# A change to a kernel

A Trainium2 kernel in Tile for eight cores. Each change is traced through the code before it is run; then its result is given, and at the end why.

## The inputs

From the reference program:

~~~python
kernel_name = 'mk_recurrent_d1_jaxref_r4_5c5fb3'
~~~

The reference program's inputs, by name, type and shape, before any split over the cores:

~~~text
L0_attn_x: bfloat16 [32, 512, 256]
L0_attn_x_proj_w: bfloat16 [64, 256]
L0_attn_dt_proj_w: bfloat16 [256, 32]
L0_attn_dt_proj_b: bfloat16 [256]
L0_attn_A_log: bfloat16 [256, 16]
L0_attn_D: bfloat16 [256]
L0_attn_x_proj_b_w: bfloat16 [64, 256]
L0_attn_dt_proj_b_w: bfloat16 [256, 32]
L0_attn_dt_proj_b_b: bfloat16 [256]
L0_attn_A_b_log: bfloat16 [256, 16]
L0_attn_D_b: bfloat16 [256]
L0_ffn_Wp1: bfloat16 [256, 128]
L0_ffn_bp1: bfloat16 [128]
L0_ffn_Wp2: bfloat16 [128, 8]
L0_ffn_bp2: bfloat16 [8]
L0_ffn_W1: bfloat16 [8, 256, 512]
L0_ffn_b1: bfloat16 [8, 512]
L0_ffn_W2: bfloat16 [8, 512, 256]
L0_ffn_b2: bfloat16 [8, 256]
L0_ffn_Wo: bfloat16 [256, 256]
L0_ffn_bo: bfloat16 [256]
~~~

## The kernel

This version passes the check below.

~~~python
import concourse.bass as bass
import concourse.tile as tile
from concourse import mybir
from concourse.kernels.custom_comms.mesh import tile_mesh_allgather_device
F32 = mybir.dt.float32
BF = mybir.dt.bfloat16
ACTF = mybir.ActivationFunctionType
ALU = mybir.AluOpType
ET = mybir.EngineType
NB, L, DI, NS, R = 4, 512, 256, 16, 32
P = "L0_attn_"
Q = "L0_ffn_"
LA = 11
def input_shard_spec():
    return {"L0_attn_x": (("core_a", "core_b", "hbm"), None, None)}
def is_b(b, k, s):
    if b == 0 and k == 0 and s < 2:
        return False
    if b == NB - 1 and k == 1 and s >= NS - 3:
        return False
    return s % 3 != 0
def kernel(tc, ins, outs):
    nc = tc.nc
    x_in, out = ins[P + "x"], outs[0]
    V, S, G, T, SY = nc.vector, nc.scalar, nc.gpsimd, nc.tensor, nc.sync
    from contextlib import ExitStack
    with ExitStack() as st:
        cst = st.enter_context(tc.sbuf_pool(name="cst", bufs=1))
        wk = st.enter_context(tc.sbuf_pool(name="wk", bufs=2))
        hp = st.enter_context(tc.sbuf_pool(name="hp", bufs=5))
        dgp = st.enter_context(tc.sbuf_pool(name="dgp", bufs=4))
        drp = st.enter_context(tc.tile_pool(name="drp", bufs=1, space=bass.MemoryType.DRAM))
        bxp = st.enter_context(tc.psum_pool(name="bxp", bufs=2))
        yp = st.enter_context(tc.psum_pool(name="yp", bufs=1))
        mp = st.enter_context(tc.psum_pool(name="mp", bufs=2))
        st.enter_context(tc.manual_schedule(engines={ET.PE, ET.Activation, ET.DVE, ET.Pool}))
        def ps(shape, dt=F32):
            return mp.tile(shape, dt, name="m", tag="m")
        xs = [cst.tile([128, 4, DI], BF, name="x%d" % b) for b in range(NB)]
        def ldx(b):
            SY.dma_start(out=xs[b][:], in_=x_in[b, :, :].rearrange("(j p) d -> p j d", p=128))
        xl = cst.tile([4, DI], BF, name="xl")
        pw = cst.tile([64, 2, DI], BF, name="pw")
        dtw = cst.tile([128, 2, 2, R], BF, name="dtw")
        al = cst.tile([128, 2, 2, NS], BF, name="al")
        dsm = cst.tile([128, 2, 2, 2], BF, name="dsm")
        wp1 = cst.tile([128, 2, 128], BF, name="wp1")
        wp2 = cst.tile([128, 8], BF, name="wp2")
        bp1 = cst.tile([128, 1], BF, name="bp1")
        bp2 = cst.tile([1, 8], BF, name="bp2")
        wo = cst.tile([128, 2, DI], BF, name="wo")
        bo = cst.tile([1, DI], BF, name="bo")
        ldx(0)
        S.dma_start(out=xl[:], in_=x_in[:, L - 1, :])
        names = (("dt_proj_w", "A_log", "D", "dt_proj_b"), ("dt_proj_b_w", "A_b_log", "D_b", "dt_proj_b_b"))
        S.dma_start(out=pw[:, 0, :], in_=ins[P + "x_proj_w"][:, :])
        SY.dma_start(out=dtw[:, :, 0, :], in_=ins[P + names[0][0]][:, :].rearrange("(h p) r -> p h r", p=128))
        S.dma_start(out=pw[:, 1, :], in_=ins[P + "x_proj_b_w"][:, :])
        SY.dma_start(out=dtw[:, :, 1, :], in_=ins[P + names[1][0]][:, :].rearrange("(h p) r -> p h r", p=128))
        S.dma_start(out=wp1[:], in_=ins[Q + "Wp1"][:, :].rearrange("(h p) d -> p h d", p=128))
        SY.dma_start(out=bp1[:], in_=ins[Q + "bp1"][:].unsqueeze(1))
        for k, (a, b_, c, d_) in enumerate(names):
            SY.dma_start(out=dsm[:, 1, k, :], in_=ins[P + d_][:].rearrange("(h p) -> p h", p=128))
        for k, (a, b_, c, d_) in enumerate(names):
            SY.dma_start(out=al[:, :, k, :], in_=ins[P + b_][:, :].rearrange("(h p) r -> p h r", p=128))
        SY.dma_start(out=wp2[:], in_=ins[Q + "Wp2"][:, :])
        SY.dma_start(out=bp2[:], in_=ins[Q + "bp2"][:].unsqueeze(0))
        for k, (a, b_, c, d_) in enumerate(names):
            SY.dma_start(out=dsm[:, 0, k, :], in_=ins[P + c][:].rearrange("(h p) -> p h", p=128))
        for b in range(1, NB):
            ldx(b)
        SY.dma_start(out=wo[:], in_=ins[Q + "Wo"][:, :].rearrange("(h p) d -> p h d", p=128))
        SY.dma_start(out=bo[:], in_=ins[Q + "bo"][:].unsqueeze(0))
        zt = wk.tile([128, 4, 512], BF, name="h1", bufs=1)
        G.memset(zt[:], 0.0)
        img = [drp.tile([16, 65536], BF, name="img%d" % k) for k in range(2)]
        for k in (1, 0):
            for q in range(4):
                SY.dma_start(out=img[k][q * 4:q * 4 + 4, :].rearrange("c (p f) -> p c f", p=128), in_=zt[:])
        ones = cst.tile([128, 128], BF, name="ones")
        ident = cst.tile([128, 128], BF, name="ident")
        identf = cst.tile([128, 128], F32, name="identf")
        mhalf = cst.tile([128, 4], F32, name="mhalf")
        mvx = cst.tile([128, NB + 1, 4, 2], F32, name="mvx")
        rsx = cst.tile([128, NB + 1, 4], F32, name="rsx")
        pre = cst.tile([128, 1], F32, name="pre")
        V.memset(ones[:], 1.0)
        V.memset(mhalf[:], -0.5)
        V.memset(mvx[:], 1.0)
        S.activation(pre[:], mhalf[:, 0:1], ACTF.Gelu)
        G.affine_select(out=ident[:], in_=ones[:], pattern=[[1, 128]], compare_op=ALU.is_equal, fill=0.0, base=0, channel_multiplier=-1)
        G.tensor_copy(identf[:], ident[:])
        at = [cst.tile([128, 1025], BF, name="a%d" % i) for i in range(LA)]
        for t in at:
            G.memset(t[:, 0:1025:512], 0.0)
        def stats(b, js):
            bs = [wk.tile([128, 6], F32, name="bs", bufs=6) for _ in js]
            for q, j in zip(bs, js):
                V.bn_stats(q[:], xs[b][:, j, :])
            for q, j in zip(bs, js):
                V.bn_aggr(mvx[:, b, j, :], q[:])
        def rstd(b, n=4):
            v = wk.tile([128, 4], F32, name="ve")
            V.tensor_scalar(v[:, 0:n], mvx[:, b, 0:n, 1], 1e-5, None, ALU.add)
            G.tensor_tensor(rsx[:, b, 0:n], v[:, 0:n], mhalf[:, 0:n], ALU.pow)
        xn = {}
        def norm(b, j):
            if j == 0:
                xn[b] = wk.tile([128, 4, DI], BF, name="xn", tag="t2", bufs=3)
            V.tensor_scalar(xn[b][:, j, :], xs[b][:, j, :], mvx[:, b, j, 0:1], rsx[:, b, j:j + 1], ALU.subtract, ALU.mult)
        xnT = [cst.tile([128, 2, 512], BF, name="xnT%d" % b) for b in range(NB)]
        def tpose_pe(b):
            m = ps([128, 2, 4, 128], BF)
            for j in range(4):
                for h in range(2):
                    T.transpose(m[:, h, j, :], xn[b][:, j, h * 128:h * 128 + 128], ident[:])
            return m[:].rearrange("p h j t -> p h (j t)")
        Wd = [[cst.tile([128, 2, DI], BF, name="Wd%d%d" % (k, q)) for q in range(2)] for k in range(2)]
        pbT = cst.tile([128, 2, 64], BF, name="pbT")
        BC = [cst.tile([128, 4, 64], BF, name="BC%d" % b) for b in range(NB)]
        de = [[cst.tile([128, 2, 512], F32, name="de%d%d" % (b, k)) for k in range(2)] for b in range(NB)]
        uT = [[cst.tile([128, 4, DI], BF, name="uT%d%d" % (b, k)) for k in range(2)] for b in range(NB)]
        CTd = [drp.tile([32, 512], BF, name="CTd%d" % b) for b in range(NB)]
        dsf = cst.tile([128, 2, 2, 2], F32, name="dsf")
        gt = [cst.tile([128, 4, DI], BF, name="gt%d" % b) for b in range(NB)]
        def bc_pe(b):
            m = ps([128, 4, 64])
            for j in range(4):
                for h in range(2):
                    T.matmul(m[:, j, :], xnT[b][:, h, j * 128:j * 128 + 128], pbT[:, h, :], start=(h == 0), stop=(h == 1))
            return m
        def sp_pe(b, k, h):
            m = ps([128, 512])
            sp_mm(m[:], b, k, h)
            return m
        def sp_mm(o, b, k, h):
            for q in range(2):
                for hi in range(2):
                    T.matmul(o, Wd[k][q][:, hi, h * 128:h * 128 + 128], xnT[b][:, hi, :], start=(q == 0 and hi == 0), stop=(q == 1 and hi == 1))
        def sp_act(m, b, k, h):
            S.activation(de[b][k][:, h, :], m[:], ACTF.Softplus, bias=dsf[:, 1, k, h:h + 1])
        def utr_pe(u):
            m = ps([128, 2, 4, 128], BF)
            for h in range(2):
                for j in range(4):
                    T.transpose(m[:, h, j, :], u[:, h, j * 128:j * 128 + 128], ident[:])
            return m
        def ut_out(b, k):
            return uT[b][k][:].rearrange("p j (h d) -> p h j d", h=2)
        def ct_pe(b):
            m = ps([32, 512])
            for h in range(2):
                T.matmul(m[:], pbT[:, h, 32:64], xnT[b][:, h, :], start=(h == 0), stop=(h == 1))
            return m
        def ct_act(m, b, eng=None):
            ct = wk.tile([32, 512], BF, name="ct")
            if eng is None:
                S.activation(ct[:], m[:], ACTF.Copy)
            else:
                eng.tensor_copy(ct[:], m[:])
            SY.dma_start(out=CTd[b][:], in_=ct[:])
        def warm(n):
            m = ps([128, 128])
            for j in range(n):
                T.matmul(m[:], ones[:], ones[:], start=(j == 0), stop=(j == n - 1))
        LR = NB
        bsl = wk.tile([128, 6], F32, name="bs", bufs=6)
        V.bn_stats(bsl[:4], xl[:])
        V.bn_aggr(mvx[:4, LR, 0, :], bsl[:4])
        rstd(LR, 1)
        bs0 = [wk.tile([128, 6], F32, name="bs", bufs=6) for _ in range(4)]
        V.bn_stats(bs0[0][:], xs[0][:, 0, :])
        V.bn_stats(bs0[1][:], xs[0][:, 1, :])
        xln = cst.tile([4, DI], F32, name="xln")
        V.tensor_scalar(xln[:], xl[:], mvx[:4, LR, 0, 0:1], rsx[:4, LR, 0:1], ALU.subtract, ALU.mult)
        V.bn_stats(bs0[2][:], xs[0][:, 2, :])
        V.bn_stats(bs0[3][:], xs[0][:, 3, :])
        for j in range(4):
            V.bn_aggr(mvx[:, 0, j, :], bs0[j][:])
        rstd(0)
        def preload(fn):
            S.activation(pre[:], mhalf[:, 0:1], fn)
        warm(36)
        wp1f = cst.tile([128, 2, 128], F32, name="wp1f")
        bp1f = cst.tile([128, 1], F32, name="bp1f")
        mp_ = ps([128, 2, 2, 32], BF)
        for h in range(2):
            for k in range(2):
                T.transpose(mp_[:, h, k, :], pw[32:64, k, h * 128:h * 128 + 128], ident[32:64, 32:64], tile_position=(32, 0))
        m = ps([128, 2, 4])
        for h in range(2):
            T.transpose(m[:, h, :], xln[:, h * 128:h * 128 + 128], identf[:4, :4])
        xlT = cst.tile([128, 2, 4], F32, name="xlT")
        V.tensor_copy(xlT[:], m[:])
        for h in range(2):
            S.activation(pbT[:].rearrange("p h (q k s) -> p h k q s", q=2, k=2)[:, h], mp_[:, h].rearrange("p k (q s) -> p k q s", q=2), ACTF.Copy)
        S.activation(wp1f[:], wp1[:], ACTF.Copy)
        S.activation(bp1f[:], bp1[:], ACTF.Copy)
        warm(4)
        m = ps([32, 2, 2, 128], BF)
        for k in range(2):
            for h in range(2):
                T.transpose(m[:, k, h, :], dtw[:, h, k, :], ident[:])
        dtwT = cst.tile([32, 2, DI], BF, name="dtwT")
        S.activation(dtwT[:].rearrange("p k (h d) -> p k h d", h=2), m[:], ACTF.Copy)
        m = ps([128, 4])
        for h in range(2):
            T.matmul(m[:], wp1f[:, h, :], xlT[:, h, :], start=(h == 0), stop=(h == 1))
        gl = cst.tile([128, 4], F32, name="gl")
        S.activation(gl[:], m[:], ACTF.Gelu, bias=bp1f[:, 0:1])
        preload(ACTF.Softplus)
        mw = bxp.tile([128, 2, 512], F32, name="bx")
        for k in range(2):
            for hi in range(2):
                T.matmul(mw[:, k, hi * DI:hi * DI + DI], pw[0:32, k, hi * 128:hi * 128 + 128], dtwT[:, k, :], start=(hi == 0), stop=(hi == 1))
            S.activation(Wd[k][0][:].rearrange("p a d -> p (a d)"), mw[:, k, :], ACTF.Copy)
        G.tensor_copy(dsf[:, 1], dsm[:, 1])
        for j in range(4):
            norm(0, j)
        V.tensor_tensor(Wd[0][1][:].rearrange("p a d -> p (a d)"), mw[:, 0, :], Wd[0][0][:].rearrange("p a d -> p (a d)"), ALU.subtract)
        warm(10)
        mt = tpose_pe(0)
        S.activation(xnT[0][:, 0, :], mt[:, 0, :], ACTF.Copy)
        V.tensor_copy(xnT[0][:, 1, :], mt[:, 1, :])
        V.tensor_tensor(Wd[1][1][:].rearrange("p a d -> p (a d)"), mw[:, 1, :], Wd[1][0][:].rearrange("p a d -> p (a d)"), ALU.subtract)
        warm(6)
        u = wk.tile([128, 2, 512], BF, name="u", tag="t2", bufs=3)
        for k in range(2):
            m = bxp.tile([128, 2, 512], F32, name="bx")
            for h in range(2):
                sp_mm(m[:, h, :], 0, k, h)
                if k == 0 and h == 1:
                    mb = bc_pe(0)
                S.activation(de[0][k][:, h, :], m[:, h, :], ACTF.Softplus, bias=dsf[:, 1, k, h:h + 1])
                if k == 0:
                    V.tensor_tensor(u[:, h], de[0][0][:, h, :], xnT[0][:, h, :], ALU.mult)
                    if h == 0:
                        pass
                    else:
                        V.tensor_copy(BC[0][:], mb[:])
        aneg = cst.tile([128, 2, 2, NS], F32, name="aneg")
        S.activation(aneg[:], al[:], ACTF.Exp)
        mu = utr_pe(u)
        for h in range(2):
            V.tensor_copy(ut_out(0, 0)[:, h], mu[:, h])
        V.tensor_scalar(aneg[:], aneg[:], -1.0, None, ALU.mult)
        ct_act(ct_pe(0), 0, V)
        rt = {"W": {}}
        def consts():
            wp2f = cst.tile([128, 8], F32, name="wp2f")
            V.tensor_copy(wp2f[:], wp2[:])
            bp2f = cst.tile([1, 8], F32, name="bp2f")
            V.tensor_copy(bp2f[:], bp2[:])
            m = ps([1, 4, 8])
            for b in range(NB):
                T.matmul(m[:, b, :], gl[:, b:b + 1], wp2f[:], start=True, stop=True)
            V.tensor_copy(dsf[:, 0], dsm[:, 0])
            dsum = cst.tile([128, 2], F32, name="dsum")
            V.tensor_tensor(dsum[:], dsf[:, 0, 0, :], dsf[:, 0, 1, :], ALU.add)
            diagd = cst.tile([128, 2, 128], BF, name="diagd")
            for h in range(2):
                V.tensor_scalar(diagd[:, h, :], ident[:], dsum[:, h:h + 1], None, ALU.mult)
            rt["diagd"] = diagd
            yield "S"
            lg = cst.tile([1, 4, 8], F32, name="lg")
            V.tensor_tensor(lg[:], m[:], bp2f[:].unsqueeze(1).to_broadcast([1, 4, 8]), ALU.add)
            mx = cst.tile([1, 4, 8], F32, name="mx")
            ix = cst.tile([1, 4, 8], mybir.dt.uint32, name="ix")
            for b in range(NB):
                V.max_with_indices(mx[:, b, :], ix[:, b, :], lg[:, b, :])
            rt["ix"] = ix
            bos = cst.tile([1, DI], BF, name="bos")
            V.tensor_scalar(bos[:], bo[:], 0.3, None, ALU.mult)
            rt["bos"] = bos
            yield "S"
        def wload(b):
            e = nc.sync.value_load(rt["ix"][0:1, b, 0:1], min_val=0, max_val=7)
            w1 = wk.tile([128, 2, 512], BF, name="w1")
            w2 = wk.tile([128, 4, DI], BF, name="w2")
            b1 = cst.tile([128, 4], BF, name="b1_%d" % b)
            b2 = cst.tile([128, 2], BF, name="b2_%d" % b)
            SY.dma_start(out=w1[:], in_=ins[Q + "W1"][bass.ds(e, 1), :, :].rearrange("e (h p) f -> p (e h) f", p=128))
            SY.dma_start(out=w2[:], in_=ins[Q + "W2"][bass.ds(e, 1), :, :].rearrange("e (h p) f -> p (e h) f", p=128))
            SY.dma_start(out=b1[:], in_=ins[Q + "b1"][bass.ds(e, 1), :].rearrange("e (h p) -> p (e h)", p=128))
            SY.dma_start(out=b2[:], in_=ins[Q + "b2"][bass.ds(e, 1), :].rearrange("e (h p) -> p (e h)", p=128))
            b1f = cst.tile([128, 4], F32, name="b1f_%d" % b)
            b2f = cst.tile([128, 2], F32, name="b2f_%d" % b)
            rt["W"][b] = (w1, w2, b1f, b2f, b1, b2)
        hold = [False]
        ready = {("de", 0), ("BC", 0)}
        ffn_up = {}
        def pipe(items):
            prev = None
            for pe, post in items:
                if prev:
                    prev[1](prev[0])
                prev = (pe(), post)
                yield
            prev[1](prev[0])
        def ut_items(b, k):
            u = wk.tile([128, 2, 512], BF, name="u", tag="t2", bufs=3)
            G.tensor_tensor(u[:], de[b][k][:], xnT[b][:], ALU.mult)
            return (lambda: utr_pe(u), lambda m: S.activation(ut_out(b, k), m[:], ACTF.Copy))
        def late_u(b, k):
            it = ut_items(b, k)
            yield "S"
            yield "S"
            yield from pipe([it])
        def prep(b):
            stats(b, (0, 1))
            yield "S"
            stats(b, (2, 3))
            yield "S"
            rstd(b)
            yield "S"
            yield "S"
            for j in range(0, 4, 2):
                norm(b, j)
                norm(b, j + 1)
                yield "S"
            yield from tpc(b)
            ready.add(("BC", b))
        def sp_items(b):
            return [(lambda k=k, h=h: sp_pe(b, k, h), lambda m, k=k, h=h: sp_act(m, b, k, h)) for k in range(2) for h in range(2)]
        def background():
            yield from consts()
            wload(0)
            ready.add(("BC", 0))
            yield from late_u(0, 1)
            for b in range(NB):
                if b < NB - 1:
                    wload(b + 1)
                    yield from prep(b + 1)
                f = ffn(b)
                f.send(None)
                while ep[0] < min(cur[0] + 9, 32 * b + 32):
                    yield "S"
                print('HOLD', b, cur[0], ep[0])
                hold[0] = True
                its = sp_items(b + 1) if b < NB - 1 else []
                yield from pipe(its + ffn_up[b])
                hold[0] = False
                yield "S"
                print('REL', b, cur[0], ep[0])
                ready.add(("de", b + 1))
                yield
                if b < NB - 1:
                    yield from late_u(b + 1, 0)
                yield from f
                if b < NB - 1:
                    yield from late_u(b + 1, 1)
        def tpc(b):
            def post(m):
                S.activation(xnT[b][:], m, ACTF.Copy)
            def bcpost(m):
                S.activation(BC[b][:], m[:], ACTF.Copy)
            yield from pipe([(lambda: tpose_pe(b), post)])
            yield from pipe([(lambda: bc_pe(b), bcpost), (lambda: ct_pe(b), lambda m: ct_act(m, b))])
        def ffn(b):
            w1, w2, b1f, b2f, b1, b2 = rt["W"][b]
            G.tensor_copy(b1f[:], b1[:])
            G.tensor_scalar(b2f[:], b2[:], 0.3, 1.0, ALU.mult, ALU.mult)
            h1 = wk.tile([128, 4, 512], BF, name="h1", bufs=1)
            rr = wk.tile([128, 2, 512], BF, name="rr")
            def up(f):
                m = ps([128, 512])
                for h in range(2):
                    T.matmul(m[:], w1[:, h, f * 128:f * 128 + 128], xnT[b][:, h, :], start=(h == 0), stop=(h == 1))
                return m
            def down(q):
                m = ps([128, 512])
                for f in range(4):
                    T.matmul(m[:], w2[:, f, q * 128:q * 128 + 128], h1[:, f, :], start=(f == 0), stop=(f == 3))
                return m
            def gate_pe(i):
                m = ps([128, 2, DI])
                for jj in range(2):
                    j = i * 2 + jj
                    for q in range(2):
                        T.matmul(m[:, jj, :], rr[:, q, j * 128:j * 128 + 128], wo[:, q, :], start=(jj == 0 and q == 0), stop=False)
                    T.matmul(m[:, jj, :], ones[0:1, :], rt["bos"][:], start=False, stop=False)
                    for h in range(2):
                        T.matmul(m[:, jj, h * 128:h * 128 + 128], xnT[b][:, h, j * 128:j * 128 + 128], ident[:], start=False, stop=(jj == 1 and h == 1))
                return m
            tz = {}
            def gate_act(m, i):
                mm = m[:].rearrange("p a d -> p (a d)")
                th = wk.tile([128, 512], BF, name="th", tag="t1", bufs=6)
                S.activation(th[:], mm, ACTF.Tanh, scale=0.5)
                tz[i] = (th, mm)
            def gate_mul(i):
                th, mm = tz[i]
                go = gt[b][:, i * 2:i * 2 + 2, :].rearrange("p a d -> p (a d)")
                V.scalar_tensor_tensor(go, th[:], 1.0, mm, ALU.add, ALU.mult)
            ffn_up[b] = [(lambda f=f: up(f), lambda m, f=f: S.activation(h1[:, f, :], m[:], ACTF.Gelu, bias=b1f[:, f:f + 1])) for f in range(4)]
            yield "S"
            yield from pipe([(lambda q=q: down(q), lambda m, q=q: S.activation(rr[:, q, :], m[:], ACTF.Identity, scale=0.3, bias=b2f[:, q:q + 1])) for q in range(2)])
            yield "S"
            for i in range(2):
                m = gate_pe(i)
                yield "S"
                gate_act(m, i)
                yield "S"
                yield "S"
                gate_mul(i)
            ready.add(("gt", b))
            print("GT", b, cur[0], ep[0])
        units = [(b, k, s) for b in range(NB) for k in range(2) for s in range(NS)]
        n = len(units)
        bx_t, h_t, hT_t, pr_t, dgB, dgC, cbt, ys = {}, {}, {}, {}, {}, {}, {}, {}
        ep, cur = [0], [0]
        def exp():
            i = ep[0]
            b, k, s = units[i]
            o = 0 if k else 1
            for h in range(2):
                S.activation(at[i % LA][:, h * 512 + 1:h * 512 + 512], de[b][k][:, h, o:o + 511], ACTF.Exp, scale=aneg[:, h, k, s:s + 1])
            ep[0] += 1
        debt = [0.0]
        def pump(i):
            c = 0
            while ep[0] < n and ep[0] < i + LA and ("de", units[ep[0]][0]) in ready:
                if ep[0] > i + 2 and (hold[0] or debt[0] + 1.22 > 2.9 or (c and not is_b(*units[i]))):
                    break
                exp()
                c += 1
                debt[0] += 1.22
        def diag(b, c, d):
            G.affine_select(out=d, in_=BC[b][:, :, c:c + 1].to_broadcast([128, 4, 128]), pattern=[[0, 4], [1, 128]], compare_op=ALU.is_equal, fill=0.0, base=0, channel_multiplier=-1)
        def scatter(b, k):
            assert ("BC", b) in ready
            for j in range(4):
                t = img[k][:]
                dst = bass.AP(tensor=t.tensor, offset=t.offset + j * 128, ap=[[513, 128], [65536, 16]])
                SY.dma_start(out=dst, in_=BC[b][:, j, k * 16:k * 16 + 16])
        def mkB(i):
            if i >= n or i in dgB:
                return
            b, k, s = units[i]
            d = dgp.tile([128, 2, 4, 128], BF, name="dgB", bufs=6)
            if b == 0 and k == 0:
                for q in range(2):
                    diag(b, k * 16 + s + q, d[:, q])
            else:
                SY.dma_start(out=d[:].rearrange("p q j t -> p q (j t)"), in_=img[k][s:s + 2, :].rearrange("q (p f) -> p q f", p=128))
            dgB[i], dgB[i + 1] = d[:, 0], d[:, 1]
        def mkC(i):
            if i < n and not is_b(*units[i]):
                b, k, s = units[i]
                dgC[i] = dgp.tile([128, 4, 128], BF, name="dgC", bufs=4)
                diag(b, 32 + k * 16 + s, dgC[i][:])
        def loadC(i):
            if i >= n or not is_b(*units[i]):
                return
            b, k, s = units[i]
            q = s // 3
            if (b, k, q) not in cbt:
                t = dgp.tile([128, 2, 512], BF, name="cb", bufs=4)
                r0 = k * 16 + 3 * q + 1
                SY.dma_start(out=t[:], in_=CTd[b][r0:r0 + 2, :].unsqueeze(0).to_broadcast([128, 2, 512]))
                cbt[b, k, q] = t
        def bx(i):
            if i >= n:
                return
            b, k, s = units[i]
            m = bxp.tile([128, 2, 512], F32, name="bx")
            bx_t[i] = m
            for h in range(2):
                for j in range(4):
                    T.matmul(m[:, h, j * 128:j * 128 + 128], uT[b][k][:, j, h * 128:h * 128 + 128], dgB[i][:, j, :], start=True, stop=True)
        def scan(i):
            b, k, s = units[i]
            h_t[i] = hp.tile([128, 1024], BF, name="h")
            x = bx_t[i][:].rearrange("p h t -> p (h t)")
            if k:
                V.tensor_tensor_scan(h_t[i][:][:, ::-1], at[i % LA][:, 1:1025][:, ::-1], x[:, ::-1], 0.0, ALU.mult, ALU.add)
            else:
                V.tensor_tensor_scan(h_t[i][:], at[i % LA][:, 0:1024], x, 0.0, ALU.mult, ALU.add)
        def tr(i):
            if is_b(*units[i]):
                return
            hT_t[i] = ps([128, 8, 128], BF)
            for j in range(8):
                T.transpose(hT_t[i][:, j, :], h_t[i][:, j * 128:j * 128 + 128], ident[:])
        def post(i):
            b, k, s = units[i]
            if is_b(b, k, s):
                p = hp.tile([128, 2, 512], BF, name="pr", bufs=3)
                c = cbt[b, k, s // 3][:, s % 3 - 1, :]
                G.tensor_tensor(p[:], h_t[i][:].rearrange("p (h t) -> p h t", h=2), c.unsqueeze(1).to_broadcast([128, 2, 512]), ALU.mult)
                pr_t[i] = p
            else:
                t = hp.tile([128, 2, 4, 128], BF, name="hT", bufs=3)
                S.activation(t[:].rearrange("p h j d -> p (h j) d"), hT_t[i][:], ACTF.Copy)
                hT_t[i] = t
        def yinit(b):
            for q in range(2):
                ys[b, q] = yp.tile([128, 2, DI], F32, name="y%d" % q)
                for jj in range(2):
                    for h in range(2):
                        t0 = (q * 2 + jj) * 128
                        T.matmul(ys[b, q][:, jj, h * 128:h * 128 + 128], xnT[b][:, h, t0:t0 + 128], rt["diagd"][:, h, :], start=(jj == 0 and h == 0), stop=False)
        left = {b: n // NB for b in range(NB)}
        def cm(i):
            b, k, s = units[i]
            if left[b] == n // NB:
                yinit(b)
            left[b] -= 1
            for j in range(4):
                y = ys[b, j // 2][:, j % 2, :]
                stop = (left[b] == 0 and j % 2 == 1)
                if is_b(b, k, s):
                    for h in range(2):
                        T.matmul(y[:, h * 128:h * 128 + 128], pr_t[i][:, h, j * 128:j * 128 + 128], ident[:], start=False, stop=stop and h == 1)
                else:
                    T.matmul(y.rearrange("p (h d) -> p h d", h=2), dgC[i][:, j, :], hT_t[i][:, :, j, :], start=False, stop=stop)
        def final(b, q, eng):
            tmp = wk.tile([128, 512], F32, name="tmp")
            V.scalar_tensor_tensor(tmp[:], ys[b, q][:].rearrange("p a d -> p (a d)"), 0.5, gt[b][:, q * 2:q * 2 + 2, :].rearrange("p a d -> p (a d)"), ALU.mult, ALU.mult)
            og = wk.tile([128, 512], BF, name="og", tag="t1", bufs=6)
            eng.tensor_tensor(og[:], tmp[:], xs[b][:, q * 2:q * 2 + 2, :].rearrange("p a d -> p (a d)"), ALU.add)
            return og
        evs = {}
        def gather(b, q, og):
            ev = wk.tile([128, 8, 512], BF, name="ev")
            tile_mesh_allgather_device(tc, ev[:], og[:], "R p f -> S p R f", replica_groups=[list(range(8))])
            evs[b, q] = ev
        def store(b, q):
            for hf in range(2):
                SY.dma_start(out=out[:, :, :].rearrange("(r q) (j p) d -> q j p r d", q=4, p=128)[b, q * 2 + hf], in_=evs[b, q][:, :, hf * 256:hf * 256 + 256])
        for i in range(0, 4, 2):
            mkB(i)
        mkC(0)
        for i in range(6):
            loadC(i)
        bx(0)
        bx(1)
        bg = background()
        post_ops = {}
        fin = {}
        pend = []
        pump(0)
        def at_step(i, f):
            post_ops.setdefault(i, []).append(f)
        at_step(2, lambda: scatter(0, 1))
        for b in range(1, NB):
            at_step(32 * b - 12, lambda b=b: scatter(b, 0))
            at_step(32 * b + 2, lambda b=b: scatter(b, 1))
        for i in range(n):
            debt[0] = max(0.0, debt[0] - 2.18)
            cur[0] = i
            for f in post_ops.pop(i, []):
                f()
            for j in range(i // 2 * 2, i + (5 if i < 12 else 9), 2):
                mkB(j)
            mkC(i + 1)
            loadC(i + 6)
            pump(i)
            scan(i)
            bx(i + 2)
            tr(i)
            pend.append((i + (3 if is_b(*units[i]) else 2), i))
            for e in [e for e in pend if e[0] <= i]:
                cm(e[1])
                pend.remove(e)
            post(i)
            if not is_b(*units[i]):
                debt[0] += 0.9
            for q in range(0 if i < 1 else 2 if i < 4 or hold[0] or is_b(*units[i]) else 1):
                r_ = next(bg, 0)
                if r_ is None:
                    debt[0] += 0.45
                elif r_ == "S":
                    break
            b = units[i][0]
            if i % 32 == 31 and b < NB - 1:
                for q in range(2):
                    at_step(i + 4, lambda b=b, q=q: fin.__setitem__((b, q), final(b, q, G)))
                    at_step(i + 7 + 6 * q, lambda b=b, q=q: gather(b, q, fin[b, q]))
                    at_step(i + 12 + 6 * q, lambda b=b, q=q: store(b, q))
        for e in pend:
            cm(e[1])
        for _ in bg:
            raise AssertionError("background work left")
        b = NB - 1
        for q in range(2):
            gather(b, q, final(b, q, V))
            store(b, q)
~~~

## The check

Each version is built for the chip and then run in the instruction-level simulator with its race detector on. The run must end, and the outputs must be finite and agree with the reference within bounds. A version can fail by a data race, a semaphore race, a deadlock, NaN or inf, wrong values, a read of memory that it has not written, or a refusal by the build. The simulator fills memory that was never written with NaN and refuses most reads of bytes that still belong to an earlier tile. Tile gives a tile its slot at its first write; tiles of one tag take their slots in the order in which the code first writes them, while other ready work may be reordered; a deadlock over slots is found when the kernel is built.

## Change 1, to the kernel above

~~~diff
--- before.py
+++ after.py
@@ -53,10 +53,10 @@
         ldx(0)
         S.dma_start(out=xl[:], in_=x_in[:, L - 1, :])
         names = (("dt_proj_w", "A_log", "D", "dt_proj_b"), ("dt_proj_b_w", "A_b_log", "D_b", "dt_proj_b_b"))
-        S.dma_start(out=pw[:, 0, :], in_=ins[P + "x_proj_w"][:, :])
-        SY.dma_start(out=dtw[:, :, 0, :], in_=ins[P + names[0][0]][:, :].rearrange("(h p) r -> p h r", p=128))
-        S.dma_start(out=pw[:, 1, :], in_=ins[P + "x_proj_b_w"][:, :])
-        SY.dma_start(out=dtw[:, :, 1, :], in_=ins[P + names[1][0]][:, :].rearrange("(h p) r -> p h r", p=128))
+        G.dma_start(out=pw[:, 0, :], in_=ins[P + "x_proj_w"][:, :])
+        S.dma_start(out=dtw[:, :, 0, :], in_=ins[P + names[0][0]][:, :].rearrange("(h p) r -> p h r", p=128))
+        G.dma_start(out=pw[:, 1, :], in_=ins[P + "x_proj_b_w"][:, :])
+        S.dma_start(out=dtw[:, :, 1, :], in_=ins[P + names[1][0]][:, :].rearrange("(h p) r -> p h r", p=128))
         S.dma_start(out=wp1[:], in_=ins[Q + "Wp1"][:, :].rearrange("(h p) d -> p h d", p=128))
         SY.dma_start(out=bp1[:], in_=ins[Q + "bp1"][:].unsqueeze(1))
         for k, (a, b_, c, d_) in enumerate(names):
@@ -160,9 +160,9 @@
                 eng.tensor_copy(ct[:], m[:])
             SY.dma_start(out=CTd[b][:], in_=ct[:])
         def warm(n):
-            m = ps([128, 128])
+            m = ps([128, 4, 128])
             for j in range(n):
-                T.matmul(m[:], ones[:], ones[:], start=(j == 0), stop=(j == n - 1))
+                T.matmul(m[:], ones[:], ones[:].unsqueeze(1).to_broadcast([128, 4, 128]), start=(j == 0), stop=(j == n - 1))
         LR = NB
         bsl = wk.tile([128, 6], F32, name="bs", bufs=6)
         V.bn_stats(bsl[:4], xl[:])
@@ -180,64 +180,61 @@
         rstd(0)
         def preload(fn):
             S.activation(pre[:], mhalf[:, 0:1], fn)
-        warm(36)
-        wp1f = cst.tile([128, 2, 128], F32, name="wp1f")
-        bp1f = cst.tile([128, 1], F32, name="bp1f")
+        warm(9)
         mp_ = ps([128, 2, 2, 32], BF)
         for h in range(2):
             for k in range(2):
                 T.transpose(mp_[:, h, k, :], pw[32:64, k, h * 128:h * 128 + 128], ident[32:64, 32:64], tile_position=(32, 0))
+        m = ps([32, 2, 2, 128], BF)
+        for k in range(2):
+            for h in range(2):
+                T.transpose(m[:, k, h, :], dtw[:, h, k, :], ident[:])
+        dtwT = cst.tile([32, 2, DI], BF, name="dtwT")
+        S.activation(dtwT[:].rearrange("p k (h d) -> p k h d", h=2), m[:], ACTF.Copy)
+        for h in range(2):
+            S.activation(pbT[:].rearrange("p h (q k s) -> p h k q s", q=2, k=2)[:, h], mp_[:, h].rearrange("p k (q s) -> p k q s", q=2), ACTF.Copy)
         m = ps([128, 2, 4])
         for h in range(2):
             T.transpose(m[:, h, :], xln[:, h * 128:h * 128 + 128], identf[:4, :4])
         xlT = cst.tile([128, 2, 4], F32, name="xlT")
         V.tensor_copy(xlT[:], m[:])
-        for h in range(2):
-            S.activation(pbT[:].rearrange("p h (q k s) -> p h k q s", q=2, k=2)[:, h], mp_[:, h].rearrange("p k (q s) -> p k q s", q=2), ACTF.Copy)
+        mw = bxp.tile([128, 2, 512], F32, name="bx")
+        for k in range(2):
+            for hi in range(2):
+                T.matmul(mw[:, k, hi * DI:hi * DI + DI], pw[0:32, k, hi * 128:hi * 128 + 128], dtwT[:, k, :], start=(hi == 0), stop=(hi == 1))
+        wp1f = cst.tile([128, 2, 128], F32, name="wp1f")
+        bp1f = cst.tile([128, 1], F32, name="bp1f")
         S.activation(wp1f[:], wp1[:], ACTF.Copy)
         S.activation(bp1f[:], bp1[:], ACTF.Copy)
-        warm(4)
-        m = ps([32, 2, 2, 128], BF)
         for k in range(2):
-            for h in range(2):
-                T.transpose(m[:, k, h, :], dtw[:, h, k, :], ident[:])
-        dtwT = cst.tile([32, 2, DI], BF, name="dtwT")
-        S.activation(dtwT[:].rearrange("p k (h d) -> p k h d", h=2), m[:], ACTF.Copy)
+            S.activation(Wd[k][0][:].rearrange("p a d -> p (a d)"), mw[:, k, :], ACTF.Copy)
         m = ps([128, 4])
         for h in range(2):
             T.matmul(m[:], wp1f[:, h, :], xlT[:, h, :], start=(h == 0), stop=(h == 1))
         gl = cst.tile([128, 4], F32, name="gl")
         S.activation(gl[:], m[:], ACTF.Gelu, bias=bp1f[:, 0:1])
         preload(ACTF.Softplus)
-        mw = bxp.tile([128, 2, 512], F32, name="bx")
-        for k in range(2):
-            for hi in range(2):
-                T.matmul(mw[:, k, hi * DI:hi * DI + DI], pw[0:32, k, hi * 128:hi * 128 + 128], dtwT[:, k, :], start=(hi == 0), stop=(hi == 1))
-            S.activation(Wd[k][0][:].rearrange("p a d -> p (a d)"), mw[:, k, :], ACTF.Copy)
         G.tensor_copy(dsf[:, 1], dsm[:, 1])
         for j in range(4):
             norm(0, j)
         V.tensor_tensor(Wd[0][1][:].rearrange("p a d -> p (a d)"), mw[:, 0, :], Wd[0][0][:].rearrange("p a d -> p (a d)"), ALU.subtract)
-        warm(10)
+        warm(5)
         mt = tpose_pe(0)
         S.activation(xnT[0][:, 0, :], mt[:, 0, :], ACTF.Copy)
         V.tensor_copy(xnT[0][:, 1, :], mt[:, 1, :])
         V.tensor_tensor(Wd[1][1][:].rearrange("p a d -> p (a d)"), mw[:, 1, :], Wd[1][0][:].rearrange("p a d -> p (a d)"), ALU.subtract)
-        warm(6)
+        warm(2)
         u = wk.tile([128, 2, 512], BF, name="u", tag="t2", bufs=3)
         for k in range(2):
             m = bxp.tile([128, 2, 512], F32, name="bx")
             for h in range(2):
                 sp_mm(m[:, h, :], 0, k, h)
-                if k == 0 and h == 1:
+                if k == 0 and h == 0:
                     mb = bc_pe(0)
+                    V.tensor_copy(BC[0][:], mb[:])
                 S.activation(de[0][k][:, h, :], m[:, h, :], ACTF.Softplus, bias=dsf[:, 1, k, h:h + 1])
                 if k == 0:
                     V.tensor_tensor(u[:, h], de[0][0][:, h, :], xnT[0][:, h, :], ALU.mult)
-                    if h == 0:
-                        pass
-                    else:
-                        V.tensor_copy(BC[0][:], mb[:])
         aneg = cst.tile([128, 2, 2, NS], F32, name="aneg")
         S.activation(aneg[:], al[:], ACTF.Exp)
         mu = utr_pe(u)
@@ -333,13 +330,15 @@
                     yield from prep(b + 1)
                 f = ffn(b)
                 f.send(None)
-                while ep[0] < min(cur[0] + 9, 32 * b + 32):
+                while ep[0] < min(cur[0] + 7, 32 * b + 32):
                     yield "S"
                 print('HOLD', b, cur[0], ep[0])
                 hold[0] = True
+                debt[0] += 1.28
                 its = sp_items(b + 1) if b < NB - 1 else []
                 yield from pipe(its + ffn_up[b])
                 hold[0] = False
+                debt[0] += 2.56
                 yield "S"
                 print('REL', b, cur[0], ep[0])
                 ready.add(("de", b + 1))
@@ -420,7 +419,7 @@
         def pump(i):
             c = 0
             while ep[0] < n and ep[0] < i + LA and ("de", units[ep[0]][0]) in ready:
-                if ep[0] > i + 2 and (hold[0] or debt[0] + 1.22 > 2.9 or (c and not is_b(*units[i]))):
+                if ep[0] > i + 2 and (hold[0] or debt[0] + 1.22 > 2.75 or (c and not is_b(*units[i]))):
                     break
                 exp()
                 c += 1
@@ -566,10 +565,10 @@
             post(i)
             if not is_b(*units[i]):
                 debt[0] += 0.9
-            for q in range(0 if i < 1 else 2 if i < 4 or hold[0] or is_b(*units[i]) else 1):
+            for q in range(0 if i < 1 else 2 if i < 4 or is_b(*units[i]) else 1):
                 r_ = next(bg, 0)
                 if r_ is None:
-                    debt[0] += 0.45
+                    debt[0] += 0.57
                 elif r_ == "S":
                     break
             b = units[i][0]
~~~

### Trace

**1. Hunks in order.**
- Loads: `pw` moves from `S` to `G`, and `dtw` from `SY` to `S`. Destination slices are unchanged.
- `warm`: the `m` tile grows to [128, 4, 128] F32 and the rhs is a broadcast `ones`.
- Prologue: the `dtw` transposes, `pbT` copies, `xlT`, `mw` matmuls and Wd copies are reordered over tags `m` and `bx`. Warm counts become 9, 5 and 2.
- `bc_pe(0)` and the BC[0] copy move from h == 1 to h == 0.
- `background`: the hold test uses `cur+7`, and debt gains 1.28 and 2.56.
- `pump`: the limit becomes 2.75.
- Main loop: a held non-b step pulls once, and each None adds 0.57.

**2. Loads.** GpSimd may issue a plain copy. `pw[:, 0, :]` and `pw[:, 1, :]` are disjoint and nothing reads `pw` earlier. The old `S` and `SY` queues cannot cast, so the dtypes already match. Readers are `pw[32:64, ...]` and `pw[0:32, ...]`, with Tile tracking both. `dtw` halves are likewise disjoint. Nothing is left unwritten.

**3. Warm operands.** The output is 4·128·4 = 2048 bytes, exactly one bank, with 512 columns. The moving operand has a zero-step middle dimension in SBUF, with the partition still in dim 0. `ones` is written by `V.memset(ones[:], 1.0)`. `m` padded to one bank already, so the total stays at bx 4 + y 2 + m 2 = 8 banks.

**4. Can the reordered prologue deadlock on the two `m` slots?** PE, ScalarE, VectorE and Pool follow written order. The `m` tiles are:
- warm(9): slot 0, no reader.
- `mp_`: slot 1.
- `dtw` transposes: slot 0, after the warm matmuls.
- `xln` transposes: slot 0, after the `dtwT` copy.
- gl: the slot freed by both `pbT` copies or by `V.tensor_copy(xlT[:], m[:])`, whichever comes first.
- warm(5): the other of these two.
- `tpose_pe(0)`: the slot freed by the gl Gelu or by warm(5), whichever comes first.
- warm(2): the other of these two.
- `mb`: the slot of `tpose_pe(0)` or of warm(2), written after both xnT copies.

ScalarE order is dtwT, pbT, wp1f, bp1f, Wd, Gelu. The dtwT and pbT copies need only PE work written before the `xln` transposes. The Wd copies need `mw`, which needs dtwT. PE reaches `mw` after the `xln` transposes, whose only ScalarE wait is dtwT. Every wait points backwards, so no cycle forms.

**5. Are the accumulation bits of `mw` disturbed?** For each k, hi = 0 carries start and clears bank k. hi = 1 writes columns 256..511, finds clear bits and overwrites. The bank is k alone, and moving the block does not add another group to it. The ScalarE copy and VectorE subtract of the same bank are ordered by Tile. The 32-row tile of `mp_` writes its own PSUM tile, so it does not share a bank with `mw`.

**6. BC[0] moved.** `bc_pe(0)` reads both xnT[0] halves and pbT, written earlier on ScalarE and VectorE. `mb` is separate from the `bx` tile. The copy precedes `u[:, 0]` on VectorE and does not need the softplus. k = 1 reuses mw's `bx` slot after the Wd[1][1] subtract, written earlier. That closes.

**7. What the schedule must satisfy.** A late background would break hard points:
- `scan(i)` needs ep > i, so REL of b must come by step 32b+31.
- `bx(32b+32)` is issued in step 32b+30, so uT[b+1][0] must be traced by 32b+29.
- `scatter` asserts BC[b+1] at 32b+20.
- `final(b)` reads gt[b] at 32b+35, while `yinit(b+1)` on PE in step 32b+34 waits for that final. gate_pe must precede it.

**8. First trip.** The initial `pump(0)` gives ep 3, debt 3.66. Then (i: ep, debt after pump):
- 0: 4, 2.70; 1: 5, 2.64; 2: 6, 2.58; 3: 7, 1.62; 4: 8, 1.56; 5: 10, 2.44; 6: 11, 2.05; 7: 12, 1.99; 8: 14, 2.44; 9: 15, 1.48; 10: 17, 2.64; 11: 18, 1.68; 12: 19, 1.86; 13: 20, 2.37.

Background: consts at 1–2, late_u(0,1) at 3–5, prep(1) from 5, norms at 9–10, tpc at 11–12. BC[1] is ready at 13, before 20. At 13 the test needs ep ≥ 20 and holds at once. Eight items follow: 1,2 at 13; 3,4 at 14; 5 at 15; 6 at 16; 7,8 at 17; the last post at 18. In step 18 `ep[0] > i + 2` is false for ep 20, so an exp is forced even while held. REL is at 19, with ep 22. late_u(1,0) runs at 20–23, so uT[1][0] is traced at 23 against 29. Gates run from 25; gate_pe(1) is at 28 and gt[0] ready at 31, before 34. uT[1][1] lands at 33, against `bx(48)` in step 46.

**9. Middle trip.** From 20 the forced path keeps ep = i+3 until debt falls; ep is 32 at 27, 40 at 33, 49 at 40. BC[2] is ready at 40 (needed at 52). HOLD at 40 needs 47 and is met. Items end at 45 with ep 49, and REL is at 46. uT[2][0] is traced at 49 against 61, and gt[1] at 57 against 66. For b = 2, BC[3] and HOLD fall at 66 with ep 75 against 73, REL at 72, and gt[2] near 83 against 98. Each trip meets its points with spare steps.

**10. Last trip.** For b = 3 there is no prep, no sp item and no late_u. The hold runs four Gelu items, then the gates. Starting near step 86 it ends before about 105, so `raise AssertionError("background work left")` is not reached. The non-b tail s ≥ 13 would still get forced exps if it needed them, since `ep[0] > i + 2` guards every break.

**11. Could one pull per held non-b step strand an `m` tile?** `pipe` runs the previous post before its next pe, so one background tile is live across a step. `tr(i)` takes the other slot and `post(i)` frees it before the pull. Gate tiles stay live over three steps; at 25–28 only unit 28 transposes beside them, at 28–31 only unit 31. Two slots suffice.

**12. Weighing.** Debt decides the order in which work is traced and issued, and the arithmetic is unchanged. The riskiest access is `bx(32)` reading uT[1][0] in step 30; `yield from late_u(b + 1, 0)` closes it at step 23. The forecast is a pass, with the remaining doubt in unseen builder behaviour for slots.

Verdict before the run: it passes the check (chance of passing: 88 in 100).

### Result

The version passed the check.

## Why change 1 passed

A near version read memory that it had not written, or went out of bounds:

~~~text
concourse.bass_interp.WorkerFailure: Worker process crashed during simulation: 1 (exit code 1), 2 (exit code 1), 3 (exit code 1), 4 (exit code 1), 5 (exit code 1), 6 (exit code 1), 7 (exit code 1), 8 (exit code 1)
Worker 1 raised RuntimeError: Attempt to read data for sbuf tensor gt0_236 (id: 70) accessed memory that's uninitialized
(The other workers' errors are in this exception's `raised`, and on stderr.)
~~~

From that version to this one:

~~~diff
--- before.py
+++ after.py
@@ -331,5 +331,5 @@
                 f = ffn(b)
                 f.send(None)
-                while ep[0] < min(cur[0] + 9, 32 * b + 32):
+                while ep[0] < min(cur[0] + 7, 32 * b + 32):
                     yield "S"
                 print('HOLD', b, cur[0], ep[0])
@@ -420,5 +420,5 @@
             c = 0
             while ep[0] < n and ep[0] < i + LA and ("de", units[ep[0]][0]) in ready:
-                if ep[0] > i + 2 and (hold[0] or debt[0] + 1.22 > 2.6 or (c and not is_b(*units[i]))):
+                if ep[0] > i + 2 and (hold[0] or debt[0] + 1.22 > 2.75 or (c and not is_b(*units[i]))):
                     break
                 exp()
~~~

The tightest place that the pacing moves is the ordering of `gt[0]` against `final(0, q)`. `at_step(i + 4, ...)` traces both finals at the start of step 35, and each reads half of `gt[0]`, which only `gate_mul` writes. The background reaches `gate_mul` only after `while ep[0] < min(cur[0] + 7, 32 * b + 32):` lets go. Recounted, ep is 20 in step 13, the test needs 20, and the hold starts there. `gate_mul(0)` is traced in step 28 and `gate_mul(1)` in step 31, four steps early.

In the near version the limit 2.6 refuses an exp at steps 0, 10 and 12, so ep is 19 in step 13, and `cur[0] + 9` asks for 22. By recount the test is first met in step 20 with ep 29. `gate_mul(0)` then falls in step 34 and `gate_mul(1)` in step 37, after `final(0, 1)` has been traced. That read finds no writer before it, so the simulator reports `gt0_236` as uninitialized. The message names the tensor but not the reader, so `final(0, 1)` is likely, by this count.

The deciding rule comes from the code plus the message: a read traced ahead of its writer has no dependency on it. The other trips keep larger margins: `gt[1]` in step 57 against 67, `gt[2]` in step 82 against 99.

The trace in hindsight. Steps 7 to 9 decided it: step 7 listed `gt[b]` against `final(b)` at 32b+35, the exact place where the near version broke, and step 8 counted "gt[0] ready at 31". The recount agrees: ep 20 and HOLD at 13, REL at 19, `uT[1][0]` at 23, HOLD at 40 with ep 49 and at 66 with ep 75. The hedged figures recount to HOLD at 84 for "near step 86" and `gt[2]` at 82 for "near 83". The step 12 choice of `uT[1][0]` as riskiest has margin 7 (23 against its read in step 30), while `gt[0]` has 4 (31 against 35). Step 12 left a doubt about unseen slot behaviour; the pass settles it for this build and simulator run, not for a chip.

To carry over. When a change retunes pacing constants that decide when background work is traced, replay the counters step by step. Compare the step of each deferred write with the fixed step of its reader, since a read traced first waits for nothing.
